# A change to a kernel

A Trainium2 kernel in raw Bass. Each change is traced through the code before it is run; then its result is given, and at the end why.

## The inputs

The reference program's inputs, by name, type and shape:

~~~text
L0_attn_a_x: float32 [8, 1024, 128]
L0_attn_a_Wqkv: float32 [384, 128]
L0_attn_a_bqkv: float32 [384]
L0_attn_a_gq: float32 [128]
L0_attn_a_gk: float32 [128]
L0_attn_a_Wout: float32 [128, 128]
L0_attn_a_bout: float32 [128]
L0_attn_a_gout: float32 [128]
L0_attn_b_time_decay: float32 [128]
L0_attn_b_time_first: float32 [128]
L0_attn_b_time_mix_k: float32 [1, 1, 128]
L0_attn_b_time_mix_v: float32 [1, 1, 128]
L0_attn_b_time_mix_r: float32 [1, 1, 128]
L0_attn_b_Wk: float32 [128, 128]
L0_attn_b_Wv: float32 [128, 128]
L0_attn_b_Wr: float32 [128, 128]
L0_attn_b_Wo: float32 [128, 128]
L0_ffn_Wr: float32 [8, 128]
L0_ffn_br: float32 [8]
L0_ffn_Wl1: float32 [8, 128, 512]
L0_ffn_bl1: float32 [8, 512]
L0_ffn_Wl2: float32 [8, 256, 128]
L0_ffn_bl2: float32 [8, 128]
L0_ffn_biases_N: float32 [8]
~~~

## The kernel

This version passes the check below. Parts that the changes do not touch are left out, as marked.

~~~python
from contextlib import ExitStack
import concourse.bass as bass
from concourse import mybir
F32 = mybir.dt.float32
F32R = mybir.dt.float32r
BF16 = mybir.dt.bfloat16
I32 = mybir.dt.int32
U32 = mybir.dt.uint32
ALU = mybir.AluOpType
ACT = mybir.ActivationFunctionType
AX = mybir.AxisListType
P = 128
BATCH, SEQ, D = 8, 1024, 128
TOKENS = BATCH * SEQ
TPC = 4
CHUNK = TPC * P
HALVES = SEQ // CHUNK
CHUNKS = TOKENS // CHUNK
TILES = TOKENS // P
HEADS, DH = 16, 8
NE, TOPK, HID = 8, 2, 256
HCH = HID // P
ROW_W = D + 2
NO_RESULT = TOKENS * TOPK
REGION = TOKENS + P
STEP = 8
XTILES = -(-(TOKENS * TOPK // P + NE - 1) // STEP) * STEP
LOADED = XTILES + STEP
RES_W = D + HEADS
BT = HALVES * TPC
RING = 4
LN_EPS, RMS_EPS, LIN_EPS = 1e-5, 1.1920929e-07, 1e-6
NO_PAST = -1e38
B_QKV, B_OUT = 0, 3 * D
B_UP, B_DOWN = B_OUT + D, B_OUT + D + NE * 2 * HID
B_ALL = B_DOWN + NE * D
K_ID, K_TRI, K_BLOCK = 0, P, 2 * P
K_HEAD = 3 * P
K_IOTA = K_HEAD + HEADS
K_REGION = K_IOTA + NE
K_PART = K_REGION + NE
K_TILE = K_PART + 1
K_TOKEN = K_TILE + LOADED
K_ALL = K_TOKEN + TILES
V_DECAY, V_FIRST, V_MIXK, V_MIXV, V_MIXR = range(5)
def program(nc, x, cosine, sine, consts, w_qkv, w_out, g_qk, g_qk_swapped, g_out, bias_cols, w_router,
            router_rows, w_up, w_down, channel, w_k, w_v, w_r, w_o, out):
    with ExitStack() as ctx:
        def sb(name, shape, dt=F32):
            return ctx.enter_context(nc.sbuf_tensor(name, shape, dt))
        def sem(name):
            return ctx.enter_context(nc.semaphore(name))
        def sem2(name):
            return [sem(f"{name}{c}") for c in range(HALVES)]
        def dram(name, shape, dt=F32):
            return nc.dram_tensor(name, shape, dt).ap()
# ... lines 57 to 64 left out
        wrouter_sb = sb("wrouter_sb", [P, NE])
        rows_sb = sb("rows_sb", [P, 2 * NE])
        up_hi = sb("up_hi", [P, NE * 2 * HID], F32R)
        down_hi = sb("down_hi", [P, NE * HCH * D], F32R)
        gqk_sb = sb("gqk_sb", [P, 2 * D])
        gqks_sb = sb("gqks_sb", [P, 2 * D])
        gout_sb = sb("gout_sb", [P, D])
# ... lines 72 to 91 left out
        ident = k_sb[:, K_ID:K_ID + P]
        halves = lambda name, shape, dt=F32: [sb(f"{name}{c}", shape, dt) for c in range(HALVES)]
# ... lines 94 to 165 left out
        xtile = [sb(f"xtile{i}", [P, ROW_W]) for i in range(STEP)]
# ... lines 167 to 169 left out
        gate = sb("gate", [P, BT * TOPK])
        gate4 = sb("gate4", [P, RING * TPC * TOPK])
        final_x, final_out = xin + xres, xsum + xmid
        hseq = sb("hseq", [P, 1 + SEQ])
        top = sb("top", [P, 1 + SEQ])
        y_num, y_den = (rope_c[:, i * TPC:(i + 1) * TPC, :].rearrange("p j n -> p (j n)") for i in range(2))
        y_b, e_r = (rope_s[:, i * TPC:(i + 1) * TPC, :].rearrange("p j n -> p (j n)") for i in range(2))
        gap, ev = (a[:].rearrange("p j n -> p (j n)") for a in rotated)
        gap_past = rope2[:].rearrange("p j n -> p (j n)")
        rwkv = squares[:].rearrange("p a j n -> p (a j n)")
        with ExitStack() as attention_only:
            scoped = lambda name, shape: [attention_only.enter_context(nc.sbuf_tensor(f"{name}{c}", shape, F32)) for c in range(HALVES)]
            hmix_t = scoped("hmix_t", [P, CHUNK])
            qf, attn = scoped("qf", [P, TPC, D]), scoped("attn", [P, TPC, D])
            qf_t, attn_t = scoped("qf_t", [P, CHUNK]), scoped("attn_t", [P, CHUNK])
            out_squares = attention_only.enter_context(nc.sbuf_tensor("out_squares", [P, TPC, D], F32))
        down_lo = sb("down_lo", [P, NE * HCH * D], F32R)
        ident_r = sb("ident_r", [P, P], F32R)
        pair2 = lambda name, shape, dt: [sb(f"{name}{i}", shape, dt) for i in range(2)]
        x_parts, xt_parts = pair2("x_parts", [P, 2, D], F32R), pair2("xt_parts", [P, 2, P], F32R)
        silu, gated = pair2("silu", [P, HID], F32), pair2("gated", [P, HID], F32)
        g_parts, gt_parts = pair2("g_parts", [P, 2, HID], F32R), pair2("gt_parts", [P, 2, HID], F32R)
        with nc.sbuf_tensor("expo", [P, 4, SEQ], F32) as expo:
            pass
        up_lo = sb("up_lo", [P, NE * 2 * HID], F32R)
        up_raw = expo[:].rearrange("p a n -> p (a n)")
        down_raw = [a[:, 1:1 + NE * HCH * D // 2] for a in (hseq, top)]
        final_y = back_x + [expo[:, i, :].rearrange("p (m d) -> p m d", d=D) for i in range(2)]
        banks = ctx.enter_context(nc.psum_tensor("banks", [P, 8, CHUNK], F32))
        bank = [banks[:, i, :] for i in range(8)]
# ... lines 200 to 209 left out
        ps_up, ps_gt, ps_xt, ps_y = (bank[2 * i:2 * i + 2] for i in range(4))
# ... lines 211 to 214 left out
        consts_in, weights_in, rope_in, experts_in = sem("consts_in"), sem("weights_in"), sem("rope_in"), sem("experts_in")
# ... lines 216 to 234 left out
        table_ready, gate_in, gate_exp = sem("table_ready"), sem("gate_in"), sem("gate_exp")
        xtile_in = [sem(f"xtile_in{i}") for i in range(STEP)]
        hi_ready, lo_ready = sem("hi_ready"), sem("lo_ready")
        xhi_ready, xlo_ready, ghi_ready, gparts_ready = sem("xhi_ready"), sem("xlo_ready"), sem("ghi_ready"), sem("gparts_ready")
        xtile_turned, xtilet_ready, up_ready, silu_ready, gated_ready = (
            sem("xtile_turned"), sem("xtilet_ready"), sem("up_ready"), sem("silu_ready"), sem("gated_ready"))
        gated_turned, gatedt_ready, y_ready, ytile_ready = (
            sem("gated_turned"), sem("gatedt_ready"), sem("y_ready"), sem("ytile_ready"))
        y_stored = [sem(f"y_stored{i}") for i in range(STEP)]
# ... lines 244 to 254 left out
        def rows(dram_ap, chunk):
            return dram_ap[bass.ds(chunk * CHUNK, CHUNK), :].rearrange("(j p) d -> p j d", p=P)
        FIRST, SECOND = 0, 1
        N_SPLIT, N_TURN, N_UP, N_GATE, N_GTURN, N_BACK = (XTILES + ahead for ahead in (5, 4, 3, 2, 1, 0))
        SCATTERS = 16 * TPC * TOPK
        def read(engine, entries, largest):
            return nc.values_load_multi_w_load_instructions(
                entries, engines=[engine], min_val=0, max_val=largest,
                skip_runtime_bounds_check_because="the table's entries are clamped where they are made")[1]
        def round_of(t, i, before):
            if isinstance(t, int):
                return (t // STEP + 1 + before) * 16
            return (t - i % STEP) * (16 // STEP) + 16 * (1 + before)
        def steps(eng, stages):
            for t in range(-5, 0):
                for ahead, stage in stages:
                    if t + ahead >= 0:
                        stage(t, t)
            with eng.Fori(0, XTILES // STEP) as n:
                for i in range(STEP):
                    for _, stage in stages:
                        stage(n * STEP + i, i)
        FIRST_USED = [(k_sb[:], consts), (wqkv_sb[:], w_qkv)]
        ROPE = [(cos_sb, cosine), (sin_sb, sine), (gqk_sb[:], g_qk), (gqks_sb[:], g_qk_swapped)]
        WEIGHTS = [(wout_sb[:], w_out), (wrouter_sb[:], w_router), (rows_sb[:], router_rows), (gout_sb[:], g_out),
                   (ch_sb[:], channel), (wkvr_sb[:, 0, :], w_k), (wkvr_sb[:, 1, :], w_v), (wkvr_sb[:, 2, :], w_r),
                   (wo_sb[:], w_o)]
        HALF_DOWN = NE * HCH * D // 2
        EXPERTS = [(up_raw, w_up)] + [(down_raw[i], w_down[:, i * HALF_DOWN:(i + 1) * HALF_DOWN]) for i in range(2)]
        @block.sync
        def _(sp):
            sp.dma_start(bias_sb[:], bias_cols).then_inc(bias_in, 16)
# ... lines 287 to 295 left out
            def load_results(chunk, dst, loaded):
                rows_of = result_dram[bass.ds(chunk * (CHUNK * TOPK), CHUNK * TOPK), :]
                sp.dma_start(dst.rearrange("p (j k) d -> p j k d", k=TOPK),
                             rows_of.rearrange("(j p k) d -> p j k d", p=P, k=TOPK)).then_inc(loaded, 16)
            def store(c, m, dst, row):
                sp.wait_ge(xres_ready[c], m)
                sp.dma_start(rows(dst, row * HALVES + c), xres[c][:]).then_inc(x_stored[c], 16)
            def tails(f):
                sp.wait_ge(tail_ready, f + 1)
                for e in range(NE):
                    row = sp.value_load(tail_i[0:1, e:e + 1], min_val=0, max_val=NE * REGION - P)
                    sp.dma_start(queue_dram[bass.ds(row, P), :], tail_rows[:]).then_inc(tails_queued, 16)
            def experts(f):
                tails(f)
                for c in range(HALVES):
                    sp.wait_ge(queued[c], 16 + SCATTERS * BATCH * (f + 1))
                sp.wait_ge(tails_queued, 16 * NE * (f + 1))
                sp.wait_ge(table_ready, f + 1)
                def load(t, i):
                    row = sp.value_load(tile_row[0:1, bass.ds(t, 1)], min_val=0, max_val=NE * REGION - P)
                    sp.dma_start(xtile[i][:], queue_dram[bass.ds(row, P), :]).then_inc(xtile_in[i], 16)
                for t in range(STEP):
                    load(t, t)
                with sp.Fori(0, XTILES // STEP) as n:
                    for i in range(STEP):
                        sp.wait_ge(gparts_ready, n * STEP + (i + 1 + f * N_GATE))
                        load(n * STEP + (i + STEP), i)
                for i in range(STEP):
                    sp.wait_ge(xtile_in[i], 16 * (LOADED // STEP) * (f + 1))
                    sp.wait_ge(y_stored[i], 16 * (N_BACK // STEP * (f + 1) + 1))
                if f == FIRST:
                    for c in range(HALVES):
                        load_results(c, back_x[c], results_in[c])
            def next_residual(m):
                for c in range(HALVES):
                    store(c, m, x1_dram, m - 1)
                    sp.dma_start(xold[c][:], rows(x, m * HALVES + c)).then_inc(xold_loaded[c], 16)
# ... lines 333 to 346 left out
            def load_sums(m):
                for c in range(HALVES):
                    sp.wait_ge(xsum_ready[c], m)
                    sp.dma_start(xin[c][:], rows(x1_dram, m * HALVES + c)).then_inc(x_loaded[c], 16)
                    load_results(m * HALVES + c, back_x[c], results_in[c])
# ... lines 352 to 358 left out
            for c in range(HALVES):
                store(c, 2 * BATCH, x3_dram, BATCH - 1)
                sp.wait_ge(x_stored[c], 16 * (2 * BATCH + 1))
            sp.dma_start(up_raw, w_up).then_inc(experts_in, 16)
            experts(SECOND)
            def load_final(i, chunk):
                sp.dma_start(final_x[i][:], rows(x3_dram, chunk)).then_inc(final_in[i], 16)
                load_results(chunk, final_y[i], final_in[i])
            def store_final(i, chunk):
                sp.dma_start(rows(out, chunk), final_out[i][:]).then_inc(out_stored[i], 16)
# ... lines 369 to 381 left out
        def _(pool):
            def scatter(m):
                pool.wait_ge(place_ready, m)
                pool.sem_inc(place_taken, 1)
                for c in range(HALVES):
                    for j in range(TPC):
                        for k in range(TOPK):
                            at = (c * TPC + j) * TOPK + k
                            nc.gpsimd.indirect_dma_start(
                                queue_dram, bass.IndirectOffsetOnAxis(ap=place_i[:, at:at + 1], axis=0),
                                hffn[c][:, j, :], None).then_inc(queued[c], 16)
            def experts(f):
                with pool.Fori(0, XTILES // STEP) as n:
                    for i in range(STEP):
                        pool.wait_ge(ytile_ready, n * STEP + (i + 1 + f * N_BACK))
                        pool.sem_inc(place_taken, 1)
                        nc.gpsimd.indirect_dma_start(
                            result_dram, bass.IndirectOffsetOnAxis(ap=result_row[i][:, 0:1], axis=0),
                            ytile[i][:], None, bounds_check=NO_RESULT - 1, oob_is_err=False).then_inc(y_stored[i], 16)
            pool.wait_ge(split_done, 1)
            for i in range(3):
                pool.dma_start(split_dram[i, :].rearrange("(p n) -> p n", p=P), bias_parts[:, i, :]).then_inc(split_out, 16)
            pool.wait_ge(split_out, 3 * 16)
            pool.wait_ge(rows_zero, 1)
            pool.dma_start(bias_rows[0:3, :], split_dram).then_inc(rows_in, 16)
            pool.wait_ge(setup_done, 1)
            for c in range(HALVES):
                pool.dma_start(queue_dram[bass.ds((c + 1) * REGION - 1, 1), :], tail_rows[0:1, :]).then_inc(queued[c], 16)
            for i in range(STEP):
                pool.dma_start(result_dram[bass.ds(NO_RESULT + P + i, 1), :], tail_rows[0:1, 0:D]).then_inc(y_stored[i], 16)
            pool.wait_ge(experts_in, 16 * len(EXPERTS))
            nc.gpsimd.tensor_copy(up_hi[:], up_raw)
            for i in range(2):
                last = nc.gpsimd.tensor_copy(down_hi[:, i * HALF_DOWN:(i + 1) * HALF_DOWN], down_raw[i])
            last.then_inc(hi_ready, 1)
            with pool.Fori(1, BATCH + 1) as m:
                scatter(m)
            experts(FIRST)
            def combine(c, m):
                pool.wait_ge(x_loaded[c], m * 16 + 16 * BATCH)
                pool.wait_ge(weighted[c], m)
                y = back_x[c].rearrange("p (j k) d -> p j k d", k=TOPK)
                nc.gpsimd.tensor_tensor(xsum[c][:], xin[c][:], y[:, :, 0, :], ALU.add).then_inc(first_added[c], 1)
                pool.wait_ge(first_added[c], m)
                nc.gpsimd.tensor_tensor(xsum[c][:], xsum[c][:], y[:, :, 1, :], ALU.add).then_inc(xsum_ready[c], 1)
            def next_sums(m):
                for c in range(HALVES):
                    pool.wait_ge(xold_copied[c], m)
                    pool.wait_ge(h_ready[c], m + BATCH)
                    pool.sem_inc(place_taken, 1)
                    combine(c, m + 1)
            for c in range(HALVES):
                combine(c, 1)
            next_sums(1)
            with pool.Fori(BATCH + 1, 2 * BATCH - 1) as m:
                next_sums(m - (BATCH - 1))
                scatter(m)
            scatter(2 * BATCH - 1)
            scatter(2 * BATCH)
            experts(SECOND)
        @block.scalar
        def _(act):
            step = [0]
            def begin():
                act.sem_clear(act_step)
                step[0] = 0
            def settle(ins):
                step[0] += 1
                ins.then_inc(act_step, 1)
                act.wait_ge(act_step, step[0])
            def deviations(c, m, var, moment, dev, ready):
                act.wait_ge(var[c], m)
                nc.scalar.activation(dev[c][:], moment[c][:, :, 1], ACT.Sqrt, bias=ln_eps[:, 0:1]).then_inc(ready[c], 1)
            def copy_turned(c, m, done, src, dst, ready):
                act.wait_ge(done[c], m)
                nc.scalar.activation(dst, src, ACT.Copy).then_inc(ready[c], 1)
            def empty_qkv(m, tiles):
                for tile in tiles:
                    c, j = divmod(tile, TPC)
                    act.wait_ge(qkv_done, m * BT + (tile + 1 - BT))
                    nc.scalar.activation(qkv[c][:, j, 0:3 * D], ps_qkv[j % 2][:, 0:3 * D], ACT.Copy).then_inc(qkv_taken, 1)
            def norms(c, m):
                act.wait_ge(qkv_taken, m * BT + ((c + 1) * TPC - BT))
                for half in range(2):
                    for j in range(TPC):
                        last = nc.scalar.activation(squares[:, half, j, :], qkv[c][:, j, half * D:(half + 1) * D], ACT.Square,
                                                    accum_out=sumsq[c][:, half, j:j + 1])
                settle(last)
                nc.scalar.activation(qk_dev[c][:], sumsq[c][:], ACT.Sqrt, bias=rms_eps[:, 0:1], scale=1.0 / D).then_inc(qkdev_ready[c], 1)
            def out_norms(c, m):
                act.wait_ge(out_ready[c], m)
                for j in range(TPC):
                    last = nc.scalar.activation(out_squares[:, j, :], tiles4(ps_half[c])[:, j, :], ACT.Square,
                                                accum_out=out_sum[c][:, j:j + 1])
                settle(last)
                nc.scalar.activation(out_dev[c][:], out_sum[c][:], ACT.Sqrt, bias=rms_eps[:, 0:1], scale=1.0 / D).then_inc(outdev_ready[c], 1)
            def scale_relu(c, m):
                act.wait_ge(rotated_ready[c], m)
                act.wait_ge(qkrstd_ready[c], m)
                for half, dst, ready in ((1, kf[c], kf_ready[c]), (0, qf[c], qf_ready[c])):
                    for j in range(TPC):
                        last = nc.scalar.activation(dst[:, j, :], rotated[c][:, j, half * D:(half + 1) * D], ACT.Relu,
                                                    scale=qk_rstd[c][:, half, j:j + 1])
                    last.then_inc(ready, 1)
# ... lines 486 to 519 left out
            def plan(f):
                if f == FIRST:
                    act.wait_ge(weights_in, 16 * len(WEIGHTS))
                    nc.scalar.activation(exp_decay[:], ch_sb[:, V_DECAY:V_DECAY + 1], ACT.Exp)
                act.wait_ge(gate_in, f + 1)
                nc.scalar.activation(small_a, small_a, ACT.Exp).then_inc(gate_exp, 1)
            def experts(f):
                def split(t, i):
                    act.wait_ge(xtile_in[(i + 5) % STEP], round_of(t + 5, i + 5, f * (LOADED // STEP)))
                    nc.scalar.activation(x_parts[(i + 5) % 2][:, 0, :], xtile[(i + 5) % STEP][:, 0:D], ACT.Copy).then_inc(xhi_ready, 1)
                def silu_up(t, i):
                    act.wait_ge(up_ready, t + (4 + f * N_UP))
                    nc.scalar.activation(silu[(i + 3) % 2][:], ps_up[(i + 3) % 2][:, 0:HID], ACT.Silu).then_inc(silu_ready, 1)
                def copy_x(t, i):
                    act.wait_ge(xtile_turned, t + (5 + f * N_TURN))
                    nc.scalar.activation(xt_parts[i % 2][:].rearrange("p a n -> p (a n)"), ps_xt[i % 2][:, 0:2 * P], ACT.Copy).then_inc(xtilet_ready, 1)
                def copy_gated(t, i):
                    act.wait_ge(gated_turned, t + (2 + f * N_GTURN))
                    nc.scalar.activation(gt_parts[(i + 1) % 2][:].rearrange("p a n -> p (a n)"), ps_gt[(i + 1) % 2], ACT.Copy).then_inc(gatedt_ready, 1)
                def copy_y(t, i):
                    act.wait_ge(y_ready, t + (1 + f * N_BACK))
                    act.wait_ge(y_stored[i], round_of(t, i, f * (N_BACK // STEP)))
                    nc.scalar.activation(ytile[i][:], ps_y[i % 2][:, 0:D], ACT.Copy).then_inc(ytile_ready, 1)
                steps(act, ((5, split), (3, silu_up), (4, copy_x), (1, copy_gated), (0, copy_y)))
            def weigh(y, g, done):
                for at in range(TPC * TOPK):
                    last = nc.scalar.activation(y[:, at, :], y[:, at, :], ACT.Copy, scale=g[:, at:at + 1])
                last.then_inc(done, 1)
            def weight(m):
                nc.scalar.activation(gate[:].rearrange("p (j k) -> p j k", k=TOPK),
                                     gate_all[:, bass.ds(m * BT - BT, BT), :], ACT.Copy).then_inc(gate_taken, 1)
                act.wait_ge(gate_taken, m)
                for c in range(HALVES):
                    act.wait_ge(results_in[c], m * 16)
                    weigh(back_x[c], gate[:, c * TPC * TOPK:(c + 1) * TPC * TOPK], weighted[c])
                act.wait_ge(weighted[HALVES - 1], m)
            def weight_final(n):
                nc.scalar.activation(gate4[:].rearrange("p (j k) -> p j k", k=TOPK),
                                     gate_all[:, bass.ds(n * (RING * TPC) - RING * TPC, RING * TPC), :], ACT.Copy).then_inc(gate_taken, 1)
                act.wait_ge(gate_taken, n + BATCH)
                for i in range(RING):
                    act.wait_ge(final_in[i], n * (2 * 16))
                    weigh(final_y[i], gate4[:, i * TPC * TOPK:(i + 1) * TPC * TOPK], final_weighted)
                act.wait_ge(final_weighted, n * RING)
            def way_in(m):
                for c in range(HALVES):
                    deviations(c, m, var_ready, moment, dev, dev_ready)
                for c in range(HALVES):
                    act.wait_ge(h_turned[c], m)
                    nc.scalar.activation(hseq[:, 1 + c * CHUNK:1 + (c + 1) * CHUNK], ps_turn3, ACT.Copy).then_inc(ht_ready[c], 1)
            def keep_sums(m):
                for c in range(HALVES):
                    act.wait_ge(xsum_ready[c], m)
                    nc.scalar.activation(xmid[c][:], xsum[c][:], ACT.Copy).then_inc(xold_copied[c], 1)
            def exponentials(m):
                act.wait_ge(past_expo, m)
# ... lines 576 to 620 left out
        def _(pe):
            def turn(dst, src):
                for j in range(TPC):
                    last = nc.tensor.transpose(dst[:, j * P:(j + 1) * P], src[:, j, 0:D], ident)
                return last
            def bias(dst, column, width, stop):
                return nc.tensor.matmul(dst, ones_bf[:], bias_rows[:, bass.ds(column, width)], start=False, stop=stop)
            def read_state(m):
                pe.wait_ge(state_ready, m)
                for c in range(HALVES):
                    pe.wait_ge(qft_ready[c], m)
                    for j in range(TPC):
                        q = qf_t[c][:, j * P:(j + 1) * P]
                        nc.tensor.matmul(tiles4(ps_half[c])[:, j, :], q, state[:, 0:D], start=True, stop=True)
                        last = nc.tensor.matmul(ps_den[c][:, j, :], q, state[:, D:RES_W], start=True, stop=True)
                last.then_inc(res_ready, 1)
# ... lines 637 to 646 left out
            def keys_values(c, m):
                pe.wait_ge(kf_ready[c], m)
                for j in range(TPC):
                    last = nc.tensor.matmul(ps_vk[:, 0:D + 1], kf[c][:, j, :], qkv[c][:, j, 2 * D:3 * D + 1],
                                            start=(c == 0 and j == 0), stop=(c == HALVES - 1 and j == TPC - 1))
                if c == HALVES - 1:
                    last.then_inc(vk_ready, 1)
            def project_out(c, m):
                pe.wait_ge(attnt_ready[c], m)
                for j in range(TPC):
                    dst = tiles4(ps_half[c])[:, j, :]
                    nc.tensor.matmul(dst, attn_t[c][:, j * P:(j + 1) * P], wout_sb[:], start=True, stop=False)
                    last = bias(dst, B_OUT, D, True)
                last.then_inc(out_ready[c], 1)
            def turn_for_router(c, m):
                pe.wait_ge(h2_ready[c], m)
                turn(ps_half[c], hffn[c]).then_inc(h2_turned[c], 1)
            def scores(m):
                for c in range(HALVES):
                    pe.wait_ge(h2t_ready[c], m)
                    for j in range(TPC):
                        last = nc.tensor.matmul(ps_score[:, c * TPC + j, :], hffn_t[c][:, j * P:(j + 1) * P], wrouter_sb[:],
                                                start=True, stop=True)
                last.then_inc(score_ready, 1)
            def ranks(m):
                pe.wait_ge(member_ready, m)
                nc.tensor.matmul(ps_rank, tri_bf[:], member[:], start=True, stop=False)
                for j in range(BT - 1):
                    nc.tensor.matmul(ps_rank[:, j + 1:, :], ones_bf[:],
                                     member[:, j:j + 1, :].to_broadcast([P, BT - 1 - j, NE]), start=False, stop=False)
                nc.tensor.matmul(ps_rank, ones_bf[:], seen[:, None, :].to_broadcast([P, BT, NE]),
                                 start=False, stop=True).then_inc(rank_ready, 1)
            def attention(done, turned, ahead):
                both = range(HALVES)
                def take_keys(c):
                    keys_values(c, turned)
                    pe.wait_ge(qf_ready[c], turned)
                    turn(ps_turn[c], qf[c]).then_inc(qf_turned[c], 1)
                if done is not None:
                    for c in both:
                        pe.wait_ge(attn_ready[c], done)
                        turn(ps_half[c], attn[c]).then_inc(attn_turned[c], 1)
                if turned is not None:
                    take_keys(0)
# ... lines 691 to 710 left out
            def plan(f):
                pe.wait_ge(seen_ready, (f + 1) * BATCH)
                nc.tensor.matmul(ps_count, ones_bf[:], seen[:], start=True, stop=True).then_inc(count_ready, 1)
            def experts(f):
                def turn_gated(t, i):
                    pe.wait_ge(gparts_ready, t + (2 + f * N_GATE))
                    at = (i + 1) % 2
                    for part in range(2):
                        for h in range(HCH):
                            last = nc.tensor.matmul(ps_gt[at][:, (part * HCH + h) * P:(part * HCH + h + 1) * P],
                                                    g_parts[at][:, part, h * P:(h + 1) * P], ident_r[:], start=True, stop=True)
                    last.then_inc(gated_turned, 1)
                def up(t, i, e):
                    pe.wait_ge(xtilet_ready, t + (4 + f * N_TURN))
                    at = (i + 3) % 2
                    cols = bass.ds(e * (2 * HID), 2 * HID)
                    nc.tensor.matmul(ps_up[at], xt_parts[at][:, 0, :], up_hi[:, cols], start=True, stop=False)
                    nc.tensor.matmul(ps_up[at], xt_parts[at][:, 0, :], up_lo[:, cols], start=False, stop=False)
                    nc.tensor.matmul(ps_up[at], xt_parts[at][:, 1, :], up_hi[:, cols], start=False, stop=False)
                    bias(ps_up[at], e * (2 * HID) + B_UP, 2 * HID, True).then_inc(up_ready, 1)
                def turn_x(t, i):
                    pe.wait_ge(xlo_ready, t + (5 + f * N_SPLIT))
                    at = i % 2
                    for part in range(2):
                        last = nc.tensor.matmul(ps_xt[at][:, part * P:(part + 1) * P], x_parts[at][:, part, :], ident_r[:], start=True, stop=True)
                    last.then_inc(xtile_turned, 1)
                def down(t, i, e):
                    pe.wait_ge(gatedt_ready, t + (1 + f * N_GTURN))
                    at = i % 2
                    y = ps_y[at][:, 0:D]
                    for h in range(HCH):
                        cols = bass.ds(e * (HCH * D) + h * D, D)
                        hi, lo = (gt_parts[at][:, part, h * P:(h + 1) * P] for part in range(2))
                        nc.tensor.matmul(y, hi, down_hi[:, cols], start=(h == 0), stop=False)
                        nc.tensor.matmul(y, hi, down_lo[:, cols], start=False, stop=False)
                        nc.tensor.matmul(y, lo, down_hi[:, cols], start=False, stop=False)
                    bias(y, e * D + B_DOWN, D, True).then_inc(y_ready, 1)
                pe.wait_ge(table_ready, f + 1)
                pe.wait_ge(lo_ready, f + 1)
                e = read(mybir.EngineType.PE, tile_expert[0:1, 0:3], NE - 1)
                for t in range(-4, 0):
                    if t + 1 >= 0:
                        turn_gated(t, t)
                    if t + 3 >= 0:
                        if t + 1 >= 2:
                            pe.wait_ge(gated_ready, t + 2 + f * N_GATE)
                        up(t, t, e[t + 3])
                    turn_x(t, t)
                with pe.Fori(0, XTILES // STEP) as n:
                    first = n * STEP
                    e = read(mybir.EngineType.PE, tile_expert[0:1, bass.ds(first, STEP + 3)], NE - 1)
                    for i in range(STEP):
                        turn_gated(first + i, i)
                        up(first + i, i, e[i + 3])
                        turn_x(first + i, i)
                        down(first + i, i, e[i])
            def turn_in(m):
                for c in range(HALVES):
                    pe.wait_ge(h_ready[c], m)
                    if c:
                        pe.wait_ge(ht_ready[0], m)
                    turn(ps_turn3, hmix[c]).then_inc(h_turned[c], 1)
            def project(dst, i):
                for c in range(HALVES):
                    part = dst[:, c * CHUNK:(c + 1) * CHUNK]
                    nc.tensor.matmul(part, wnow_sb[:, i, :], hseq[:, 1 + c * CHUNK:1 + (c + 1) * CHUNK], start=True, stop=False)
                    last = nc.tensor.matmul(part, wpast_sb[:, i, :], hseq[:, c * CHUNK:(c + 1) * CHUNK], start=False, stop=True)
                return last
            def mix_keys(m):
                for c in range(HALVES):
                    pe.wait_ge(ht_ready[c], m)
                project(ps_k, 0).then_inc(k_ready, 1)
# ... lines 783 to 826 left out
        def _(dve):
            step = [0]
            def begin():
                dve.sem_clear(dve_step)
                step[0] = 0
            def mark(ins):
                step[0] += 1
                ins.then_inc(dve_step, 1)
                return step[0]
            def need(count):
                dve.wait_ge(dve_step, count)
            def settle(ins):
                need(mark(ins))
# ... lines 840 to 871 left out
            def normalise_for_experts(m):
                for c in both:
                    dve.wait_ge(queued[c], m * SCATTERS + (16 - SCATTERS))
                normalise(m, xres, moment2, dev2_ready, dev2, rstd2, hffn, h2_ready)
# ... lines 876 to 897 left out
            def place(m):
                dve.wait_ge(rank_ready, m)
                nc.vector.tensor_reduce(seen_new[:], member[:].rearrange("p j e -> p e j"), AX.X, ALU.add)
                settle(nc.vector.tensor_tensor(place8[:], ps_rank, k_sb[:, None, K_REGION:K_REGION + NE].to_broadcast([P, BT, NE]), ALU.add))
                nc.vector.tensor_tensor(seen[:], seen[:], seen_new[:], ALU.add).then_inc(seen_ready, 1)
                settle(nc.vector.tensor_tensor(picked[:], onehot[:], place8[:, :, None, :].to_broadcast([P, BT, TOPK, NE]), ALU.mult))
                settle(nc.vector.tensor_reduce(place_f[:], picked[:], AX.X, ALU.add))
                nc.vector.tensor_copy(place_i[:], place_f[:].rearrange("p j k -> p (j k)")).then_inc(place_ready, 1)
            def plan(f):
# ... lines 907 to 930 left out
                settle(nc.vector.tensor_reduce(top_all[:], score_all[:], AX.X, ALU.max))
                nc.vector.tensor_tensor(small_a, score_all[:], top_all[:, :, None].to_broadcast([P, TILES, NE]), ALU.subtract).then_inc(gate_in, 1)
                dve.wait_ge(gate_exp, f + 1)
                if f == FIRST:
# ... lines 935 to 938 left out
                settle(nc.vector.reciprocal(gate_sum[:], gate_sum[:]))
                nc.vector.tensor_tensor(gate_all[:], gate_w[:], gate_sum[:, :, None].to_broadcast([P, TILES, TOPK]), ALU.mult).then_inc(gates_ready, 1)
                if f == FIRST:
                    dve.wait_ge(hi_ready, 1)
                    nc.vector.tensor_copy(ident_r[:], ident)
                    for i in range(2):
                        part = slice(i * HALF_DOWN, (i + 1) * HALF_DOWN)
                        nc.vector.tensor_tensor(down_lo[:, part], down_raw[i], down_hi[:, part].bitcast(F32), ALU.subtract)
                else:
                    dve.wait_ge(experts_in, 16 * (len(EXPERTS) + 1))
                nc.vector.tensor_tensor(up_lo[:], up_raw, up_hi[:].bitcast(F32), ALU.subtract).then_inc(lo_ready, 1)
            def experts(f):
                def split(t, i):
                    dve.wait_ge(xhi_ready, t + (6 + f * N_SPLIT))
                    at = (i + 5) % 2
                    nc.vector.tensor_tensor(x_parts[at][:, 1, :], xtile[(i + 5) % STEP][:, 0:D], x_parts[at][:, 0, :].bitcast(F32),
                                            ALU.subtract).then_inc(xlo_ready, 1)
                def gate(t, i, full):
                    at, slot = i % 2, (i + 2) % STEP
                    if full:
                        dve.wait_ge(gparts_ready, t + (1 + f * N_GATE))
                    dve.wait_ge(silu_ready, t + (3 + f * N_UP))
                    nc.vector.tensor_tensor(gated[at][:], silu[at][:], ps_up[at][:, HID:2 * HID], ALU.mult).then_inc(gated_ready, 1)
                    dve.wait_ge(y_stored[slot], round_of(t + 2, i + 2, f * (N_BACK // STEP)))
                    nc.vector.scalar_tensor_tensor(result_row[slot][:], xtile[slot][:, D + 1:ROW_W], expert_all[:, bass.ds(t + 2, 1)],
                                                   xtile[slot][:, D:D + 1], ALU.is_equal, ALU.add)
                    if full:
                        dve.wait_ge(gated_turned, t + (1 + f * N_GTURN))
                    dve.wait_ge(gated_ready, t + (3 + f * N_GATE))
                    nc.vector.tensor_copy(g_parts[at][:, 0, :], gated[at][:]).then_inc(ghi_ready, 1)
                    dve.wait_ge(ghi_ready, t + (3 + f * N_GATE))
                    nc.vector.tensor_tensor(g_parts[at][:, 1, :], gated[at][:], g_parts[at][:, 0, :].bitcast(F32),
                                            ALU.subtract).then_inc(gparts_ready, 1)
                for t in range(-5, 0):
                    split(t, t)
                    if t + 2 >= 0:
                        gate(t, t, False)
                with dve.Fori(0, XTILES // STEP) as n:
                    for i in range(STEP):
                        split(n * STEP + i, i)
                        gate(n * STEP + i, i, True)
            def invert_norms(m):
                for c in both:
                    dve.wait_ge(qkdev_ready[c], m)
                    nc.vector.reciprocal(qk_rstd[c][:], qk_dev[c][:]).then_inc(qkrstd_ready[c], 1)
# ... lines 984 to 994 left out
            def divide(m):
# ... lines 996 to 1001 left out
                for c in both:
                    need(settled[c])
                    nc.vector.tensor_tensor(heads(attn[c][:]), heads(tiles4(ps_half[c])),
                                            rden[c][:, :, :, None].to_broadcast([P, TPC, HEADS, DH]), ALU.mult).then_inc(attn_ready[c], 1)
            def residual(m):
                scaled = []
# ... lines 1008 to 1047 left out
            def way_in_moments(m):
                for c in both:
                    dve.wait_ge(xsum_ready[c], m - BATCH)
                moments(xsum, stats, moment, var_ready)
            def way_in_rows(m):
                normalise(m, xsum, moment, dev_ready, dev, rstd, hmix, h_ready)
            before, after = slice(0, SEQ), slice(1, 1 + SEQ)
            def exponents(row):
                dve.wait_ge(k_ready, row)
                settle(nc.vector.tensor_tensor_scan(top[:, after], w_sb[:].to_broadcast([P, SEQ]), ps_k, top[:, 0:1], ALU.add, ALU.max))
                settle(nc.vector.scalar_tensor_tensor(gap_past, top[:, before], w_sb[:, 0:1], ps_k, ALU.add, ALU.subtract))
                nc.vector.tensor_scalar(expo[:, 2, :], gap_past, 0.0, None, ALU.min)
                nc.vector.tensor_scalar(expo[:, 3, :], gap_past, -1.0, 0.0, ALU.mult, ALU.min).then_inc(past_expo, 1)
                nc.vector.scalar_tensor_tensor(gap, ps_k, ch_sb[:, V_FIRST:V_FIRST + 1], top[:, before],
                                               ALU.add, ALU.subtract).then_inc(now_expo, 1)
                dve.wait_ge(now_expo, row)
            def states(row):
                dve.wait_ge(past_ex, row)
                dve.wait_ge(v_ready, row)
                settle(nc.vector.tensor_tensor(ev, expo[:, 3, :], ps_v, ALU.mult))
                return (mark(nc.vector.tensor_tensor_scan(num[:, after], expo[:, 2, :], ev, num[:, 0:1], ALU.mult, ALU.add)),
                        mark(nc.vector.tensor_tensor_scan(den[:, after], expo[:, 2, :], expo[:, 3, :], den[:, 0:1], ALU.mult, ALU.add)))
# ... lines 1070 to 1166 left out
def kernel(**inputs):
# ... lines 1168 to 1170 left out
    def wide(v):
        return np.ascontiguousarray(np.broadcast_to(v.reshape(1, -1), (P, v.size)))
    def dense(a):
        return np.ascontiguousarray(a)
    a = {k: np.asarray(v) for k, v in inputs.items()}
    at = lambda name: a["L0_attn_a_" + name]
# ... lines 1177 to 1180 left out
    by_feature = lambda t: dense(np.tile(np.repeat(t, 2, axis=1), (1, HEADS)).reshape(SEQ // P, P, D).transpose(1, 0, 2))
    sign = np.tile(np.array([-1.0, 1.0], np.float32), D // 2)
# ... lines 1183 to 1185 left out
    part, feature = np.arange(P), np.arange(D)
# ... lines 1187 to 1212 left out
    args = {name: nc.dram_tensor(name, v.shape, mybir.dt.from_np(v.dtype), kind="ExternalInput").ap()
            for name, v in arrays.items()}
    out = nc.dram_tensor("out", (TOKENS, D), F32, kind="ExternalOutput").ap()
# ... lines 1216 to 1219 left out
~~~

## The check

Each version is built for the chip and then run in the instruction-level simulator with its race detector on. The run must end, and the outputs must be finite and agree with the reference within bounds. A version can fail by a data race, a semaphore race, a deadlock, NaN or inf, wrong values, a read of memory that it has not written, or a refusal by the build. The simulator fills memory that was never written with NaN and refuses most reads of bytes that still belong to an earlier tile.

## Change 1, to the kernel above

~~~diff
--- before.py
+++ after.py
@@ -65,7 +65,7 @@
         wrouter_sb = sb("wrouter_sb", [P, NE])
         rows_sb = sb("rows_sb", [P, 2 * NE])
         up_hi = sb("up_hi", [P, NE * 2 * HID], F32R)
-        down_hi = sb("down_hi", [P, NE * HCH * D], F32R)
+        wdown_sb = sb("wdown_sb", [P, NE * HCH * D])
         gqk_sb = sb("gqk_sb", [P, 2 * D])
         gqks_sb = sb("gqks_sb", [P, 2 * D])
         gout_sb = sb("gout_sb", [P, D])
@@ -183,17 +183,13 @@
             qf, attn = scoped("qf", [P, TPC, D]), scoped("attn", [P, TPC, D])
             qf_t, attn_t = scoped("qf_t", [P, CHUNK]), scoped("attn_t", [P, CHUNK])
             out_squares = attention_only.enter_context(nc.sbuf_tensor("out_squares", [P, TPC, D], F32))
-        down_lo = sb("down_lo", [P, NE * HCH * D], F32R)
-        ident_r = sb("ident_r", [P, P], F32R)
         pair2 = lambda name, shape, dt: [sb(f"{name}{i}", shape, dt) for i in range(2)]
-        x_parts, xt_parts = pair2("x_parts", [P, 2, D], F32R), pair2("xt_parts", [P, 2, P], F32R)
-        silu, gated = pair2("silu", [P, HID], F32), pair2("gated", [P, HID], F32)
-        g_parts, gt_parts = pair2("g_parts", [P, 2, HID], F32R), pair2("gt_parts", [P, 2, HID], F32R)
+        xt_parts = pair2("xt_parts", [P, 2, P], F32R)
+        silu, gated, gated_t = (pair2(name, [P, HID], F32) for name in ("silu", "gated", "gated_t"))
         with nc.sbuf_tensor("expo", [P, 4, SEQ], F32) as expo:
             pass
         up_lo = sb("up_lo", [P, NE * 2 * HID], F32R)
         up_raw = expo[:].rearrange("p a n -> p (a n)")
-        down_raw = [a[:, 1:1 + NE * HCH * D // 2] for a in (hseq, top)]
         final_y = back_x + [expo[:, i, :].rearrange("p (m d) -> p m d", d=D) for i in range(2)]
         banks = ctx.enter_context(nc.psum_tensor("banks", [P, 8, CHUNK], F32))
         bank = [banks[:, i, :] for i in range(8)]
@@ -235,9 +231,9 @@
         table_ready, gate_in, gate_exp = sem("table_ready"), sem("gate_in"), sem("gate_exp")
         xtile_in = [sem(f"xtile_in{i}") for i in range(STEP)]
         hi_ready, lo_ready = sem("hi_ready"), sem("lo_ready")
-        xhi_ready, xlo_ready, ghi_ready, gparts_ready = sem("xhi_ready"), sem("xlo_ready"), sem("ghi_ready"), sem("gparts_ready")
-        xtile_turned, xtilet_ready, up_ready, silu_ready, gated_ready = (
-            sem("xtile_turned"), sem("xtilet_ready"), sem("up_ready"), sem("silu_ready"), sem("gated_ready"))
+        xhi_ready, xlo_ready = sem("xhi_ready"), sem("xlo_ready")
+        xtile_turned, up_ready, silu_ready, gated_ready = (
+            sem("xtile_turned"), sem("up_ready"), sem("silu_ready"), sem("gated_ready"))
         gated_turned, gatedt_ready, y_ready, ytile_ready = (
             sem("gated_turned"), sem("gatedt_ready"), sem("y_ready"), sem("ytile_ready"))
         y_stored = [sem(f"y_stored{i}") for i in range(STEP)]
@@ -255,7 +251,7 @@
         def rows(dram_ap, chunk):
             return dram_ap[bass.ds(chunk * CHUNK, CHUNK), :].rearrange("(j p) d -> p j d", p=P)
         FIRST, SECOND = 0, 1
-        N_SPLIT, N_TURN, N_UP, N_GATE, N_GTURN, N_BACK = (XTILES + ahead for ahead in (5, 4, 3, 2, 1, 0))
+        N_TURN, N_UP, N_GATE, N_GTURN, N_BACK = (XTILES + ahead for ahead in (5, 3, 2, 1, 0))
         SCATTERS = 16 * TPC * TOPK
         def read(engine, entries, largest):
             return nc.values_load_multi_w_load_instructions(
@@ -279,8 +275,7 @@
         WEIGHTS = [(wout_sb[:], w_out), (wrouter_sb[:], w_router), (rows_sb[:], router_rows), (gout_sb[:], g_out),
                    (ch_sb[:], channel), (wkvr_sb[:, 0, :], w_k), (wkvr_sb[:, 1, :], w_v), (wkvr_sb[:, 2, :], w_r),
                    (wo_sb[:], w_o)]
-        HALF_DOWN = NE * HCH * D // 2
-        EXPERTS = [(up_raw, w_up)] + [(down_raw[i], w_down[:, i * HALF_DOWN:(i + 1) * HALF_DOWN]) for i in range(2)]
+        EXPERTS = [(up_raw, w_up), (wdown_sb[:], w_down)]
         @block.sync
         def _(sp):
             sp.dma_start(bias_sb[:], bias_cols).then_inc(bias_in, 16)
@@ -318,7 +313,7 @@
                     load(t, t)
                 with sp.Fori(0, XTILES // STEP) as n:
                     for i in range(STEP):
-                        sp.wait_ge(gparts_ready, n * STEP + (i + 1 + f * N_GATE))
+                        sp.wait_ge(gated_ready, n * STEP + (i + 1 + f * N_GATE))
                         load(n * STEP + (i + STEP), i)
                 for i in range(STEP):
                     sp.wait_ge(xtile_in[i], 16 * (LOADED // STEP) * (f + 1))
@@ -410,10 +405,7 @@
             for i in range(STEP):
                 pool.dma_start(result_dram[bass.ds(NO_RESULT + P + i, 1), :], tail_rows[0:1, 0:D]).then_inc(y_stored[i], 16)
             pool.wait_ge(experts_in, 16 * len(EXPERTS))
-            nc.gpsimd.tensor_copy(up_hi[:], up_raw)
-            for i in range(2):
-                last = nc.gpsimd.tensor_copy(down_hi[:, i * HALF_DOWN:(i + 1) * HALF_DOWN], down_raw[i])
-            last.then_inc(hi_ready, 1)
+            nc.gpsimd.tensor_copy(up_hi[:], up_raw).then_inc(hi_ready, 1)
             with pool.Fori(1, BATCH + 1) as m:
                 scatter(m)
             experts(FIRST)
@@ -524,23 +516,20 @@
                 act.wait_ge(gate_in, f + 1)
                 nc.scalar.activation(small_a, small_a, ACT.Exp).then_inc(gate_exp, 1)
             def experts(f):
-                def split(t, i):
-                    act.wait_ge(xtile_in[(i + 5) % STEP], round_of(t + 5, i + 5, f * (LOADED // STEP)))
-                    nc.scalar.activation(x_parts[(i + 5) % 2][:, 0, :], xtile[(i + 5) % STEP][:, 0:D], ACT.Copy).then_inc(xhi_ready, 1)
+                def copy_gated(t, i):
+                    act.wait_ge(gated_turned, t + (2 + f * N_GTURN))
+                    nc.scalar.activation(gated_t[(i + 1) % 2][:], ps_gt[(i + 1) % 2][:, 0:HID], ACT.Copy).then_inc(gatedt_ready, 1)
                 def silu_up(t, i):
                     act.wait_ge(up_ready, t + (4 + f * N_UP))
                     nc.scalar.activation(silu[(i + 3) % 2][:], ps_up[(i + 3) % 2][:, 0:HID], ACT.Silu).then_inc(silu_ready, 1)
-                def copy_x(t, i):
-                    act.wait_ge(xtile_turned, t + (5 + f * N_TURN))
-                    nc.scalar.activation(xt_parts[i % 2][:].rearrange("p a n -> p (a n)"), ps_xt[i % 2][:, 0:2 * P], ACT.Copy).then_inc(xtilet_ready, 1)
-                def copy_gated(t, i):
-                    act.wait_ge(gated_turned, t + (2 + f * N_GTURN))
-                    nc.scalar.activation(gt_parts[(i + 1) % 2][:].rearrange("p a n -> p (a n)"), ps_gt[(i + 1) % 2], ACT.Copy).then_inc(gatedt_ready, 1)
+                def split_x(t, i):
+                    act.wait_ge(xtile_turned, t + (6 + f * N_TURN))
+                    nc.scalar.activation(xt_parts[(i + 5) % 2][:, 0, :], ps_xt[(i + 5) % 2][:, 0:P], ACT.Copy).then_inc(xhi_ready, 1)
                 def copy_y(t, i):
                     act.wait_ge(y_ready, t + (1 + f * N_BACK))
                     act.wait_ge(y_stored[i], round_of(t, i, f * (N_BACK // STEP)))
                     nc.scalar.activation(ytile[i][:], ps_y[i % 2][:, 0:D], ACT.Copy).then_inc(ytile_ready, 1)
-                steps(act, ((5, split), (3, silu_up), (4, copy_x), (1, copy_gated), (0, copy_y)))
+                steps(act, ((1, copy_gated), (3, silu_up), (5, split_x), (0, copy_y)))
             def weigh(y, g, done):
                 for at in range(TPC * TOPK):
                     last = nc.scalar.activation(y[:, at, :], y[:, at, :], ACT.Copy, scale=g[:, at:at + 1])
@@ -713,15 +702,13 @@
                 nc.tensor.matmul(ps_count, ones_bf[:], seen[:], start=True, stop=True).then_inc(count_ready, 1)
             def experts(f):
                 def turn_gated(t, i):
-                    pe.wait_ge(gparts_ready, t + (2 + f * N_GATE))
+                    pe.wait_ge(gated_ready, t + (2 + f * N_GATE))
                     at = (i + 1) % 2
-                    for part in range(2):
-                        for h in range(HCH):
-                            last = nc.tensor.matmul(ps_gt[at][:, (part * HCH + h) * P:(part * HCH + h + 1) * P],
-                                                    g_parts[at][:, part, h * P:(h + 1) * P], ident_r[:], start=True, stop=True)
+                    for h in range(HCH):
+                        last = nc.tensor.transpose(ps_gt[at][:, h * P:(h + 1) * P], gated[at][:, h * P:(h + 1) * P], ident)
                     last.then_inc(gated_turned, 1)
                 def up(t, i, e):
-                    pe.wait_ge(xtilet_ready, t + (4 + f * N_TURN))
+                    pe.wait_ge(xlo_ready, t + (4 + f * N_TURN))
                     at = (i + 3) % 2
                     cols = bass.ds(e * (2 * HID), 2 * HID)
                     nc.tensor.matmul(ps_up[at], xt_parts[at][:, 0, :], up_hi[:, cols], start=True, stop=False)
@@ -729,31 +716,23 @@
                     nc.tensor.matmul(ps_up[at], xt_parts[at][:, 1, :], up_hi[:, cols], start=False, stop=False)
                     bias(ps_up[at], e * (2 * HID) + B_UP, 2 * HID, True).then_inc(up_ready, 1)
                 def turn_x(t, i):
-                    pe.wait_ge(xlo_ready, t + (5 + f * N_SPLIT))
-                    at = i % 2
-                    for part in range(2):
-                        last = nc.tensor.matmul(ps_xt[at][:, part * P:(part + 1) * P], x_parts[at][:, part, :], ident_r[:], start=True, stop=True)
-                    last.then_inc(xtile_turned, 1)
+                    slot = (i + 5) % STEP
+                    pe.wait_ge(xtile_in[slot], round_of(t + 5, i + 5, f * (LOADED // STEP)))
+                    nc.tensor.transpose(ps_xt[(i + 5) % 2][:, 0:P], xtile[slot][:, 0:D], ident).then_inc(xtile_turned, 1)
                 def down(t, i, e):
                     pe.wait_ge(gatedt_ready, t + (1 + f * N_GTURN))
-                    at = i % 2
-                    y = ps_y[at][:, 0:D]
+                    y = ps_y[i % 2][:, 0:D]
                     for h in range(HCH):
-                        cols = bass.ds(e * (HCH * D) + h * D, D)
-                        hi, lo = (gt_parts[at][:, part, h * P:(h + 1) * P] for part in range(2))
-                        nc.tensor.matmul(y, hi, down_hi[:, cols], start=(h == 0), stop=False)
-                        nc.tensor.matmul(y, hi, down_lo[:, cols], start=False, stop=False)
-                        nc.tensor.matmul(y, lo, down_hi[:, cols], start=False, stop=False)
+                        nc.tensor.matmul(y, gated_t[i % 2][:, h * P:(h + 1) * P], wdown_sb[:, bass.ds(e * (HCH * D) + h * D, D)],
+                                         start=(h == 0), stop=False)
                     bias(y, e * D + B_DOWN, D, True).then_inc(y_ready, 1)
                 pe.wait_ge(table_ready, f + 1)
                 pe.wait_ge(lo_ready, f + 1)
                 e = read(mybir.EngineType.PE, tile_expert[0:1, 0:3], NE - 1)
-                for t in range(-4, 0):
+                for t in range(-5, 0):
                     if t + 1 >= 0:
                         turn_gated(t, t)
                     if t + 3 >= 0:
-                        if t + 1 >= 2:
-                            pe.wait_ge(gated_ready, t + 2 + f * N_GATE)
                         up(t, t, e[t + 3])
                     turn_x(t, t)
                 with pe.Fori(0, XTILES // STEP) as n:
@@ -940,43 +919,25 @@
                 nc.vector.tensor_tensor(gate_all[:], gate_w[:], gate_sum[:, :, None].to_broadcast([P, TILES, TOPK]), ALU.mult).then_inc(gates_ready, 1)
                 if f == FIRST:
                     dve.wait_ge(hi_ready, 1)
-                    nc.vector.tensor_copy(ident_r[:], ident)
-                    for i in range(2):
-                        part = slice(i * HALF_DOWN, (i + 1) * HALF_DOWN)
-                        nc.vector.tensor_tensor(down_lo[:, part], down_raw[i], down_hi[:, part].bitcast(F32), ALU.subtract)
                 else:
                     dve.wait_ge(experts_in, 16 * (len(EXPERTS) + 1))
                 nc.vector.tensor_tensor(up_lo[:], up_raw, up_hi[:].bitcast(F32), ALU.subtract).then_inc(lo_ready, 1)
             def experts(f):
-                def split(t, i):
-                    dve.wait_ge(xhi_ready, t + (6 + f * N_SPLIT))
-                    at = (i + 5) % 2
-                    nc.vector.tensor_tensor(x_parts[at][:, 1, :], xtile[(i + 5) % STEP][:, 0:D], x_parts[at][:, 0, :].bitcast(F32),
-                                            ALU.subtract).then_inc(xlo_ready, 1)
-                def gate(t, i, full):
-                    at, slot = i % 2, (i + 2) % STEP
-                    if full:
-                        dve.wait_ge(gparts_ready, t + (1 + f * N_GATE))
-                    dve.wait_ge(silu_ready, t + (3 + f * N_UP))
-                    nc.vector.tensor_tensor(gated[at][:], silu[at][:], ps_up[at][:, HID:2 * HID], ALU.mult).then_inc(gated_ready, 1)
+                def place_rows(t, i):
+                    slot = (i + 2) % STEP
+                    dve.wait_ge(xtile_in[slot], round_of(t + 2, i + 2, f * (LOADED // STEP)))
                     dve.wait_ge(y_stored[slot], round_of(t + 2, i + 2, f * (N_BACK // STEP)))
                     nc.vector.scalar_tensor_tensor(result_row[slot][:], xtile[slot][:, D + 1:ROW_W], expert_all[:, bass.ds(t + 2, 1)],
                                                    xtile[slot][:, D:D + 1], ALU.is_equal, ALU.add)
-                    if full:
-                        dve.wait_ge(gated_turned, t + (1 + f * N_GTURN))
-                    dve.wait_ge(gated_ready, t + (3 + f * N_GATE))
-                    nc.vector.tensor_copy(g_parts[at][:, 0, :], gated[at][:]).then_inc(ghi_ready, 1)
-                    dve.wait_ge(ghi_ready, t + (3 + f * N_GATE))
-                    nc.vector.tensor_tensor(g_parts[at][:, 1, :], gated[at][:], g_parts[at][:, 0, :].bitcast(F32),
-                                            ALU.subtract).then_inc(gparts_ready, 1)
-                for t in range(-5, 0):
-                    split(t, t)
-                    if t + 2 >= 0:
-                        gate(t, t, False)
-                with dve.Fori(0, XTILES // STEP) as n:
-                    for i in range(STEP):
-                        split(n * STEP + i, i)
-                        gate(n * STEP + i, i, True)
+                def gate(t, i):
+                    dve.wait_ge(silu_ready, t + (3 + f * N_UP))
+                    nc.vector.tensor_tensor(gated[i % 2][:], silu[i % 2][:], ps_up[i % 2][:, HID:2 * HID], ALU.mult).then_inc(gated_ready, 1)
+                def split_x(t, i):
+                    dve.wait_ge(xhi_ready, t + (6 + f * N_TURN))
+                    at = (i + 5) % 2
+                    nc.vector.tensor_tensor(xt_parts[at][:, 1, :], ps_xt[at][:, 0:P], xt_parts[at][:, 0, :].bitcast(F32),
+                                            ALU.subtract).then_inc(xlo_ready, 1)
+                steps(dve, ((2, place_rows), (2, gate), (5, split_x)))
             def invert_norms(m):
                 for c in both:
                     dve.wait_ge(qkdev_ready[c], m)
~~~

### Trace

1. The hunks in order:
 - `down_hi` (F32R) becomes `wdown_sb` (F32), the same 8192 bytes per partition.
 - After the `attention_only` scope, `down_lo`, `ident_r`, `x_parts`, `g_parts` and `gt_parts` go, `gated_t` comes, and `down_raw` goes.
 - Semaphores `ghi_ready`, `gparts_ready` and `xtilet_ready` go.
 - `N_SPLIT` goes and `N_TURN` becomes XTILES + 5.
 - `EXPERTS` has two loads instead of three.
 - SP's reload waits on `gated_ready`.
 - Pool casts only `up_hi`.
 - ACT's stages become `copy_gated`, `silu_up`, `split_x`, `copy_y`.
 - PE transposes `xtile` and `gated` in fp32 with `ident`, and `down` is plain fp32.
 - DVE's `plan` loses the `down_lo` work; its stages become `place_rows`, `gate`, `split_x`.

2. `wdown_sb`: who writes it before PE reads it? SP through `(wdown_sb[:], w_down)`, then `experts_in`. Pool waits `16 * len(EXPERTS)` = 32 and posts `hi_ready`; DVE waits that and posts `lo_ready`; PE waits `lo_ready`. The chain covers the read. DVE's wait in the second `plan` is for 16 * 3 = 48, which is the two loads plus SP's reload of `up_raw`. The counts agree.

3. Addresses of the second hunk. The names in `attention_only` are freed when its `with` closes, and the following `sb` calls take that space again; `up_lo` reuses `expo` the same way. Per partition, from the scope's base:
 - `hmix_t` two × 2048: 0 to 4096.
 - `qf`: 4096 to 8192.
 - `attn`: 8192 to 12288.
 - `qf_t`: 12288 to 16384.
 - `attn_t`: 16384 to 20480.
 - `out_squares`: 20480 to 22528.

 Before the change, what lay after the scope was `down_lo` 8192, `ident_r` 512, `x_parts` 2048, `xt_parts` 2048, `silu` 2048, `gated` 2048, `g_parts` 4096 and `gt_parts` 4096, in all 25088. So `expo` began at 25088, past 22528, clear of every attention tensor.

 After the change: `xt_parts` 2048, `silu` 2048, `gated` 2048, `gated_t` 2048, in all 8192. `expo` is 4 * 1024 * 4 = 16384 bytes and now lies at 8192 to 24576. It covers `attn`, `qf_t`, `attn_t` and `out_squares`.

4. Is `expo` live while attention runs? `up_raw = expo[:].rearrange(...)` is the target of the first EXPERTS load. Pool executes `pool.wait_ge(experts_in, 16 * len(EXPERTS))` and `tensor_copy(up_hi[:], up_raw)` before `with pool.Fori(1, BATCH + 1) as m: scatter(m)`. So the load has to land before the first scatter, and the scatters run row by row with attention: `normalise_for_experts(m)` waits `queued[c]` at `m * SCATTERS + (16 - SCATTERS)`, 16 at m = 1 and 16 + SCATTERS at m = 2. Row 2 cannot finish before Pool has passed its cast. Then `plan(FIRST)`, after all eight rows (`pe.wait_ge(seen_ready, (f + 1) * BATCH)`), reads `up_raw` again for `up_lo`. Therefore `up_raw` must hold w_up from the start until after attention.

5. Does anything order the row-1 accesses? `out_norms` on ACT writes `out_squares` after `out_ready`; DVE's `divide` writes `attn[c]` after PE's state read; neither printed chain contains `experts_in` or `hi_ready`. The row-1 wait on `queued[c]` reaches 16 from the Pool tail DMA issued before Pool's `experts_in` wait, so it carries no order with the cast. DVE's printed wait on `hi_ready` stands in `plan`, after attention. SP's load lines 287 to 295 are left out, and so is part of `divide`; SP could hold the load back, yet then it would land on attention's live bytes while row 1 runs. Either way the `w_up` DMA write and Pool's read of `up_raw` share bytes with row-1 writes of `attn` and `out_squares`, and no printed wait separates them. Even on a lucky schedule, rows 2 to 8 overwrite `up_raw` before DVE subtracts.

6. The remaining places, `xt_parts`. ACT `split_x(t)` writes slot (t+5)%2, last read by `up(t)` for tile t+3. It waits `xtile_turned` >= t + 6, from `turn_x(t)`, which follows `up(t)` on PE. The Trainium skill's TensorE page says matmuls start and complete in program order, so the reads are over. DVE's low half follows by `xhi_ready`.

7. `ps_xt`: `turn_x(t)` rewrites the bank of tile t+3. `up(t)` just before waits `xlo_ready` >= t + 4, hence DVE and ACT have left that bank. In the prologue t = -5 and -4 use different banks, and t = -3 waits for 1. DVE reads one PSUM and one SBUF operand, which is legal.

8. `gated`: `gate(t)` writes tile t+2 over tile t. It needs `silu_ready` t + 3, hence `up(t-1)`, which follows `turn_gated(t-1)`, the reader of tile t. `silu` and `ps_up` are rewritten for tile t+3 only after `turn_gated(t)` has waited `gated_ready` t + 2. The removed PE prologue wait needed t >= 1 and never ran. `ps_gt` and `gated_t` are closed by `down(t-1)` preceding `turn_gated(t)`.

9. SP reload and `result_row`: count t + 1 of `gated_ready` means tile t is gated, after `place_rows` on DVE and after its transpose. For Pool, `place_rows` precedes `gate`, whose increment leads to `ytile_ready`. At i = 5, `round_of(t + 5, ...)` gives 16n + 32 for slot 2, the right round.

10. Deadlock? `copy_gated(t)` needs `gate(t-1)`, `silu_up(t)` needs DVE `split_x(t-2)`, and `split_x(t)` on ACT needs only `turn_x(t)`. DVE's `gate(t)` needs `silu_up(t-1)`. No cycle exists. XTILES = 136, and the stage totals 141, 139, 138, 137, 136 match the new constants.

11. Weighing: the pipeline itself is sound. The fault is the address shift: 25088 shrinks to 8192, and `up_raw` slides under attention's scratch while both are live. Unordered accesses to the same SBUF bytes come in the first row; the read of the overwritten `up_raw` would come later, in `plan`. The forecast is a data race, with wrong values second.

Verdict before the run: it fails with a data race (chance of passing: 5 in 100).

### Result

The version failed with a data race.

~~~text
RaceCondition: Single-core race (core 0)
WRITE(qf_t0) without proper synchronization with prior op READ(expo) which is Pool instruction #19, but this WRITE is only synchronized with Pool instructions through #4.
Prior Instruction I-1271 :  PL TensorCopy wait:S[experts_in]>=32 out=[dt.float32r@up_hi_set:[[4096, 128], [1, 4096]]] in=[dt.float32@expo_set:[[4096, 128], [1, 4096]]]  update:S[hi_ready]++1
Current Instruction I-1729 : ACT Activation wait:S[qf_turned0]>=1 out=[dt.float32@qf_t0_set:[[512, 128], [1, 512]]] in=[dt.float32@banks_set+2048:[[4096, 128], [1, 512]], 0, 1, 0] func=ActivationFunctionType.Copy  update:S[qft_ready0]++1
~~~

## Trying a fix

Steps 3 and 5 found it: `qf_t0` at 12288 to 14336 lies inside `expo` at 8192 to 24576. ACT #I-1729 waits `qf_turned0`>=1, which reaches only Pool #4, not cast #19 (I-1271). `expo` and `up_lo` need bytes outside the scope, so both go ahead of it.

~~~diff
--- before.py
+++ after.py
@@ -178,4 +178,7 @@
         gap_past = rope2[:].rearrange("p j n -> p (j n)")
         rwkv = squares[:].rearrange("p a j n -> p (a j n)")
+        with nc.sbuf_tensor("expo", [P, 4, SEQ], F32) as expo:
+            pass
+        up_lo = sb("up_lo", [P, NE * 2 * HID], F32R)
         with ExitStack() as attention_only:
             scoped = lambda name, shape: [attention_only.enter_context(nc.sbuf_tensor(f"{name}{c}", shape, F32)) for c in range(HALVES)]
@@ -187,7 +190,4 @@
         xt_parts = pair2("xt_parts", [P, 2, P], F32R)
         silu, gated, gated_t = (pair2(name, [P, HID], F32) for name in ("silu", "gated", "gated_t"))
-        with nc.sbuf_tensor("expo", [P, 4, SEQ], F32) as expo:
-            pass
-        up_lo = sb("up_lo", [P, NE * 2 * HID], F32R)
         up_raw = expo[:].rearrange("p a n -> p (a n)")
         final_y = back_x + [expo[:, i, :].rearrange("p (m d) -> p m d", d=D) for i in range(2)]
~~~

`expo` and `up_lo` take 0 to 16384 from the old base and attention 16384 to 38912, below the earlier peak of 41472. The four pairs reuse 16384 to 24576, over `hmix_t` and `qf` as in the failing version, and are first written after `plan`. The risks are an SBUF allocation in a left-out line after the scope, which would now land on attention's bytes, and a pipeline fault that the early race hid. Both look small. Chance of passing: 88 in 100.

The patched version passed the check.

The pass confirms that placing `expo` and `up_lo` ahead of the scope removes the overlap, and no second fault showed in the simulator; the patched version was not run on a chip. It cures the fault and adds no wait. The four pairs still reuse `hmix_t` and `qf`. It keeps the whole pipeline of the change and gives up only the reuse of attention's bytes by `expo` and `up_lo`: the region counted in step 3 now reaches 38912 bytes per partition instead of 24576. The two hunks are one move, tested together.

## Why change 1 failed

The rule is that two tensors may share SBUF bytes only when neither is written while the other's data is still needed, and when each write is ordered after the last access to the data that it replaces. The message states the ordering half; the overlap comes from the allocation code. Before the change, the sizes of `down_lo`, `ident_r` and the `pair2` tensors protected `up_raw`, with no wait behind them.

A chip would be harmed (not run): the Trainium skill says engines run in parallel and synchronize only through semaphores. Later rows would also overwrite `up_raw` before `plan` reads it to form `up_lo`.

The trace in hindsight. The forecast was right. Step 3 decided it with its byte sum, and it lists `qf_t` among the covered tensors. Steps 4 and 5 supplied the live range of `up_raw` and the missing order. Step 5 names `attn` and `out_squares` as the clashing writes, while the message names `qf_t0`, from the same overlap. Step 5 rested partly on left-out lines of SP and `divide`; its open doubt about the load is settled for Pool's read, which is not ordered with ACT's first-row write. The second fault, `up_lo` computed from overwritten `up_raw`, never showed in a run of its own; the patched version lacks it, since `expo` no longer shares attention's bytes.

To carry over. When a change shrinks or removes buffers allocated after a scope has closed, add up the bytes again: a later tensor may slide onto the scope's old addresses while both are still in use. Check that the data in the shared bytes is no longer needed when the other tensor is written, and that something orders the two uses.
